# A change to a kernel

A Trainium2 kernel in raw Bass. Each change is traced through the code before it is run; then its result is given, and at the end why.

## The inputs

The reference program's inputs, by name, type and shape:

~~~text
x: float32 [64, 128, 256]
ctx_1024: float32 [64, 128, 256]
L0_xattn_Wq: float32 [256, 16]
L0_xattn_bq: float32 [16]
L0_xattn_Wout: float32 [256, 256]
L0_xattn_bout: float32 [256]
L0_ffn_w_gate: float32 [704, 256]
L0_ffn_w_up: float32 [704, 256]
L0_ffn_w_down: float32 [256, 704]
~~~

## The kernel

This version passes the check below. Parts that the changes do not touch are left out, as marked.

~~~python
from contextlib import ExitStack
import concourse.bass as bass
from concourse import mybir
ALU = mybir.AluOpType
ACT = mybir.ActivationFunctionType
AX = mybir.AxisListType
RMAX = bass.bass_isa.ReduceOp.max
F32 = mybir.dt.float32
F16 = mybir.dt.float16
BF16 = mybir.dt.bfloat16
U16 = mybir.dt.uint16
U32 = mybir.dt.uint32
P = 128
B, L, D = 64, 128, 256
DH = 16
HEADS = D // DH
FF = 704
K_TOP = 12
BLK = 16
NBX = D // BLK
NBH = FF // BLK
ROWS8 = L // HEADS
LN_EPS = 1e-5
KC = D // P
DCH = 2 * FF // P
LOCH = (FF + P - 1) // P
HALF = FF - (LOCH - 1) * P
UP = 1.0 + 2.0 ** -23
DOWN = 1.0 - 2.0 ** -23
SIXTH = UP / 6.0
TINY = 1e-12
# ... lines 32 to 34 left out
X_SCALE = 2.0 ** 11
W_TILES = 8
STEPS_A = B // W_TILES
UNITS = W_TILES // 2
GU_CH = 2 * FF // P
SEGS = [(256 * c, 256 * min(2, GU_CH - c)) for c in range(0, GU_CH, 2)] + [(256 * GU_CH + FF * j, FF) for j in range(2)]
WCOLS = 256 * GU_CH + 2 * FF
K_H, K_X, K_Q, K_S, K_W = 4, 3, 6, 2, 7
FIRST, END = -6, 68
def need(eng, sem, count):
    if not isinstance(count, int) or count > 0:
        eng.wait_ge(sem, count)
def high_half(ap):
    return ap.bitcast(U16).rearrange("p (n two) -> p n two", two=2)[:, :, 1]
def build(nc, x, ctx, wq, bq, wout, bout, w_gate, w_up, w_down, out):
    es = ExitStack()
    with es:
        def sb(name, shape, dt=F32):
            return es.enter_context(nc.sbuf_tensor(name, shape, dt))
        def sem(name):
            return es.enter_context(nc.semaphore(name))
        g_dram = nc.dram_tensor("g_scratch", [P, 2 * P], F32, kind="Internal").ap()
        w_dram = nc.dram_tensor("w_scratch", [P, 2 * P], F32, kind="Internal").ap()
        a_dram = nc.dram_tensor("a_scratch", [B * ROWS8, D], F32, kind="Internal").ap()
        xs = sb("xs", [P, B, D])
# ... lines 60 to 73 left out
        w_raw = sb("w_raw", [P, WCOLS])
        w_bm = sb("w_bm", [P, WCOLS // BLK])
        w_rs = sb("w_rs", [P, WCOLS // BLK])
        w_s = sb("w_s", [P, WCOLS // BLK])
        w_q = [sb(f"w_q_{part}", [P, WCOLS], F16) for part in ("hi", "lo")]
        w_max = sb("w_max", [P, 2])
        w_pow = sb("w_pow", [P, 2])
        w_inv = sb("w_inv", [P, 2])
        w_fac = sb("w_fac", [P, 2])
        inv_gu = sb("inv_gu", [P, 1])
        inv_out = sb("inv_out", [P, 1])
        h_fac = sb("h_fac", [P, 1])
        h_tmp = sb("h_tmp", [P, 2])
        ctx_sb = sb("ctx_sb", [P, 2, W_TILES, D])
# ... lines 88 to 141 left out
        ps = es.enter_context(nc.psum_tensor("ps", [P, 8, 512], F32))
        def bank(k):
            return ps[:, k, :]
        def bank16(k):
            return ps[:, k, :].bitcast(F16).rearrange("p (c n) -> p c n", n=P)
# ... lines 147 to 154 left out
        in_loaded = [s["in_loaded0"], s["in_loaded1"]]
        attn_loaded = [s["attn_loaded0"], s["attn_loaded1"]]
        stored = [s["stored0"], s["stored1"]]
        def pairs(eng, step, lo, hi, n0, n1):
            for i in range(lo, 2 * n0):
                step(i, i % 2)
            with eng.Fori(n0, n1) as n:
                step(n * 2, 0)
                step(n * 2 + 1, 1)
            for i in range(2 * n1, hi):
                step(i, i % 2)
        def on(i, lo, hi):
            return not isinstance(i, int) or lo <= i < hi
        def gu_out(p):
            return ps[:, 3 * p:3 * p + 3, :].rearrange("p k n -> p (k n)")
        FILLS = []
# ... lines 171 to 178 left out
        def evacuate_weights(eng, which):
            for f, (kind, part, a, b) in enumerate(FILLS):
                eng.wait_ge(s["w_tr"], f + 1)
                src = bank16(f % 4)
                if kind == "gu":
                    flat = src.rearrange("p c n -> p (c n)")
                    runs = [(0, 0, NBH), (FF, 1, 64 - NBH)] if b == 0 else [(0, 1, 2 * NBH - 64)]
                    for at, m, nb in runs:
                        b0 = 0 if b == 0 else 64 - NBH
                        dst = guT[part][:, a, m * FF:(m + 1) * FF].rearrange("p (i b) -> p b i", i=BLK)[:, b0:b0 + nb, :]
                        eng.activation(dst, flat[:, at:at + nb * BLK].rearrange("p (b i) -> p b i", i=BLK), ACT.Copy)
                else:
                    dst = (dT_hi if part == 0 else dT_lo)[:, a:a + b, :]
                    eng.activation(dst.rearrange("p c n -> p (c n)"),
                                   src.rearrange("p c n -> p (c n)")[:, 0:b * D], ACT.Copy)
                eng.drain().then_inc(s["w_ev"], 1)
        LOOP_A = (1, STEPS_A // 2)
        LOOP_B = (3, 29)
        block = es.enter_context(nc.Block())
        @block.sync
        def _(sp):
            full = FF // P
            gate_v = w_raw[:, 0:256 * full].rearrange("p (c n) -> p c n", n=D)
            sp.dma_start(gate_v, w_gate[0:full * P].rearrange("(c p) n -> p c n", p=P)).then_inc(s["w_loaded"], 16)
            mid = w_raw[:, 256 * full:256 * (full + 1)]
            sp.dma_start(mid[0:HALF], w_gate[full * P:FF]).then_inc(s["w_loaded"], 16)
            sp.dma_start(mid[HALF:P], w_up[0:P - HALF]).then_inc(s["w_loaded"], 16)
            up_v = w_raw[:, 256 * (full + 1):256 * GU_CH].rearrange("p (c n) -> p c n", n=D)
            sp.dma_start(up_v, w_up[P - HALF:FF].rearrange("(c p) n -> p c n", p=P)).then_inc(s["w_loaded"], 16)
            down_v = w_raw[:, 256 * GU_CH:WCOLS].rearrange("p (c n) -> p c n", n=FF)
            sp.dma_start(down_v, w_down.rearrange("(c p) n -> p c n", p=P)).then_inc(s["w_loaded"], 16)
            def load(i, p):
                if on(i, 2, STEPS_A):
                    sp.wait_ge(s["trc"], (i - 1) * UNITS)
                sp.dma_start(xs[:, bass.ds(i * W_TILES, W_TILES), :],
                             x[bass.ds(i * W_TILES, W_TILES)].rearrange("b l d -> l b d")).then_inc(in_loaded[p], 16)
                sp.dma_start(ctx_sb[:, p], ctx[bass.ds(i * W_TILES, W_TILES)].rearrange("b l d -> l b d")
                             ).then_inc(in_loaded[p], 16)
            load(0, 0)
            sp.dma_start(wq_sb[:, :, :], wq.rearrange("(c p) n -> p c n", p=P)).then_inc(s["small_loaded"], 16)
            sp.dma_start(bq_bc[:, :], bq.rearrange("(a n) -> a n", a=1).broadcast_to([P, DH])
                         ).then_inc(s["small_loaded"], 16)
            sp.dma_start(bout_bc[:, :], bout.rearrange("(a n) -> a n", a=1).broadcast_to([P, D])
                         ).then_inc(s["small_loaded"], 16)
            sp.dma_start(wout_sb[:, :, :], wout.rearrange("(c p) n -> p c n", p=P)).then_inc(s["small_loaded"], 16)
            load(1, 1)
            with sp.Fori(*LOOP_A) as n:
                load(n * 2, 0)
                load(n * 2 + 1, 1)
            sp.wait_ge(s["g_ev"], 2)
            sp.dma_start(g_dram, g2[:, :, :].rearrange("p a n -> p (a n)")).then_inc(s["g_io"], 16)
            sp.wait_ge(s["g_io"], 16)
            sp.dma_start(dg[:, :], bass.AP(g_dram.tensor, 0, [[2 * P + 1, P], [1, P]])).then_inc(s["g_io"], 16)
            sp.wait_ge(s["t_steps"], 11)
            sp.dma_start(w_dram, w2[:, :, :].rearrange("p a n -> p (a n)")).then_inc(s["t_io"], 16)
            sp.wait_ge(s["t_io"], 16)
            sp.dma_start(cT[:, :], bass.AP(w_dram.tensor, P, [[2 * P - 1, P], [1, P]])).then_inc(s["t_io"], 16)
            sp.wait_ge(s["t_steps"], 16)
            sp.dma_start(a_dram.rearrange("(g p) n -> p g n", p=P), a_sb[:, :, :]).then_inc(s["a_io"], 16)
            sp.wait_ge(s["a_io"], 16)
            def step(i, p):
                if on(i, -6, 58):
                    a = i + 6
                    need(sp, s["x1_done"], a - 1)
                    row = a_dram[bass.ds(a * ROWS8, ROWS8), :]
                    src = bass.AP(a_dram.tensor, row.offset, [[0, HEADS], [D, ROWS8], [1, D]])
                    sp.dma_start(attn[:, p, :], src).then_inc(attn_loaded[p], 16)
                if on(i, 4, 68):
                    j = i - 4
                    sp.wait_ge(s["f_done"], j + 1)
                    sp.dma_start(out[bass.ds(j, 1)].rearrange("a l d -> (a l) d"), ob[:, p, :]
                                 ).then_inc(stored[p], 16)
            pairs(sp, step, FIRST, END, *LOOP_B)
            sp.wait_ge(stored[0], 16 * (B // 2))
            sp.wait_ge(stored[1], 16 * (B // 2))
        @block.gpsimd
        def _(pool):
            pool.memset(ident[:], 0.0).then_inc(s["consts"], 1)
            pool.memset(ones[:], 1.0).then_inc(s["consts"], 1)
            pool.memset(zeros[:], 0.0).then_inc(s["consts"], 1)
            pool.memset(neg_half[:], -0.5)
            pool.memset(neg_one[:], -1.0)
            pool.memset(eps_sb[:], LN_EPS).then_inc(s["consts"], 1)
            pool.wait_ge(s["consts"], 4)
            pool.affine_select(out=ident[:], in_=ident[:], compare_op=ALU.not_equal, fill=1.0, base=0,
                               pattern=[[-1, P]], channel_multiplier=1).then_inc(s["consts"], 1)
            pool.wait_ge(s["consts"], 5)
            pool.tensor_copy(ident16[:], ident[:]).then_inc(s["consts"], 1)
            pool.wait_ge(s["w_steps"], 2)
            pool.partition_all_reduce(w_pow[:], w_max[:], P, RMAX).then_inc(s["w_pool"], 1)
            def w_lo(g):
                o, n = SEGS[g]
                nb = n // BLK
                pool.wait_ge(s["w_hi"], g + 1)
                if n == FF:
                    hi = w_q[0][:, o:o + n].rearrange("p (i b) -> p b i", i=BLK)
                    lo = w_q[1][:, o:o + n].rearrange("p (i b) -> p b i", i=BLK)
                    v = hb[:, g % 2, 0:n].rearrange("p (b i) -> p b i", i=BLK)
                    pool.tensor_tensor(lo, v, hi, ALU.subtract).then_inc(s["w_lo"], 1)
                else:
                    for c in range(n // 256):
                        a = o + 256 * c
                        hi = w_q[0][:, a:a + 256].rearrange("p (i b) -> p b i", i=BLK)
                        lo = w_q[1][:, a:a + 256].rearrange("p (i b) -> p b i", i=BLK)
                        v = hb[:, g % 2, 256 * c:256 * c + 256].rearrange("p (b i) -> p b i", i=BLK)
                        last = pool.tensor_tensor(lo, v, hi, ALU.subtract)
                    last.then_inc(s["w_lo"], 1)
            def rstd(mv, ve, r, nmr, width, done, base):
                pool.tensor_tensor(nmr, mv[..., 0], neg_one[:, 0:width], ALU.mult)
                pool.tensor_tensor(ve, mv[..., 1], eps_sb[:, 0:width], ALU.add).then_inc(done, 1)
                pool.wait_ge(done, base + 1)
                pool.tensor_tensor(r, ve, neg_half[:, 0:width], ALU.pow).then_inc(done, 1)
                pool.wait_ge(done, base + 2)
                pool.tensor_tensor(nmr, nmr, r, ALU.mult).then_inc(done, 1)
            def step_a(i, p):
                pool.wait_ge(s["stats"], 2 * (i + 1))
                if on(i, 2, STEPS_A):
                    pool.wait_ge(s["xn_a"], UNITS * (i - 1))
                rstd(a_mv[:, p], a_ve[:, p], a_r[:, p], a_nmr[:, p], W_TILES, s["pool_a"], 3 * i)
            def keep_v(i, p):
                pool.wait_ge(s["qk_ev"], i + 1)
                pool.tensor_copy(v_all[:, bass.ds(i, 1), :], qk[:, p, 1:2, :]).then_inc(s["v_kept"], 1)
            for g in range(len(SEGS)):
                w_lo(g)
            step_a(0, 0)
            step_a(1, 1)
            with pool.Fori(*LOOP_A) as n:
                step_a(n * 2, 0)
                keep_v(n * 2 - 2, 0)
                step_a(n * 2 + 1, 1)
                keep_v(n * 2 - 1, 1)
            keep_v(STEPS_A - 2, 0)
            keep_v(STEPS_A - 1, 1)
            def step(i, p):
                o = (p + 1) % 2
                if on(i, -4, 60):
                    a = i + 4
                    pool.wait_ge(attn_loaded[p], 16 * (a // 2 + 1) if isinstance(a, int) else 8 * (a - p) + 16)
                    pool.tensor_tensor(xs[:, bass.ds(a, 1), :], xs[:, bass.ds(a, 1), :], attn[:, p:p + 1, :],
                                       ALU.add).then_inc(s["x1_done"], 1)
                if on(i, 1, 65):
                    j = i - 1
                    pool.wait_ge(s["h_steps"], K_H * (j + 1))
                    need(pool, s["h4_steps"], K_Q * (j - 2) + 1)
                    pool.tensor_tensor(y_h[:, o, :].rearrange("p (i b) -> p i b", i=BLK),
                                       hb[:, o, :].rearrange("p (i b) -> p i b", i=BLK),
                                       h_bm[:, o, 2:3, :].broadcast_to([P, BLK, NBH]), ALU.mult).then_inc(s["yh"], 1)
                if on(i, -2, 62):
                    a = i + 2
                    pool.wait_ge(s["x4_steps"], K_Q * a + 5)
                    pool.wait_ge(s["x_sl"], a + 1)
                    need(pool, s["tb2"], a - 1)
                    pool.tensor_tensor(xq[:, p, 1, :].rearrange("p (i b) -> p i b", i=BLK),
                                       qb2[:, :].rearrange("p (i b) -> p i b", i=BLK),
                                       x_sl[:, p:p + 1, :].broadcast_to([P, BLK, NBX]), ALU.mult).then_inc(s["lox"], 1)
                if on(i, 2, 66):
                    j = i - 2
                    pool.wait_ge(s["h4_steps"], K_Q * j + 5)
                    pool.wait_ge(s["h_sl"], j + 1)
                    need(pool, s["tb2"], j + 3)
                    pool.tensor_tensor(hq[:, p, FF:2 * FF].rearrange("p (i b) -> p i b", i=BLK),
                                       qb[:, :].rearrange("p (i b) -> p i b", i=BLK),
                                       h_sl[:, p:p + 1, :].broadcast_to([P, BLK, NBH]), ALU.mult).then_inc(s["loh"], 1)
                if on(i, 1, 65):
                    j = i - 1
                    pool.wait_ge(s["h_sc"], 2 * (j + 1))
                    pool.tensor_tensor(h_sl[:, o, :], h_bm[:, o, 3, :], h_sh[:, o, :], ALU.subtract).then_inc(s["h_sl"], 1)
                if on(i, -3, 61):
                    a = i + 3
                    pool.wait_ge(s["x_steps"], K_X * (a + 1))
                    need(pool, s["x4_steps"], K_Q * (a - 2) + 1)
                    pool.tensor_tensor(y_x[:, o, :].rearrange("p (i b) -> p i b", i=BLK),
                                       xn[:, o, :].rearrange("p (b i) -> p i b", i=BLK),
                                       x_bm[:, o, 2:3, :].broadcast_to([P, BLK, NBX]), ALU.mult).then_inc(s["yx"], 1)
                    pool.wait_ge(s["x_sc"], 2 * (a + 1))
                    pool.tensor_tensor(x_sl[:, o, :], x_bm[:, o, 3, :], x_sh[:, o, :], ALU.subtract).then_inc(s["x_sl"], 1)
                if on(i, 4, 68):
                    j = i - 4
                    pool.wait_ge(s["o_ev"], j + 1)
                    need(pool, stored[p], 8 * (j - p) if not isinstance(i, int) else 16 * (j // 2))
                    pool.tensor_tensor(ob[:, p:p + 1, :], of[:, p:p + 1, :], xs[:, bass.ds(j, 1), :],
                                       ALU.add).then_inc(s["f_done"], 1)
                if on(i, -4, 60):
                    a = i + 4
                    pool.wait_ge(s["st_steps"], K_S * (a + 1))
                    need(pool, s["xn_ready"], a - 1)
                    rstd(s_mv[:, p:p + 1], s_ve[:, p], s_r[:, p], s_nmr[:, p], 1, s["pool_st"], a * 3)
            pairs(pool, step, FIRST, END, *LOOP_B)
        @block.scalar
        def _(act):
            def w_hi(g):
                o, n = SEGS[g]
                act.wait_ge(s["w_steps"], 7 + K_W * (g + 1))
                width = n if n == FF else 256
                for c in range(n // width):
                    a = o + width * c
                    last = act.activation(w_q[0][:, a:a + width].rearrange("p (i b) -> p b i", i=BLK),
                                          hb[:, g % 2, width * c:width * (c + 1)].rearrange("p (b i) -> p b i", i=BLK),
                                          ACT.Copy)
                last.then_inc(s["w_hi"], 1)
            for g in range(len(SEGS)):
                w_hi(g)
            def step_a(i, p):
                for u in range(UNITS):
                    n = i * UNITS + u
                    if u == 0:
                        act.wait_ge(s["pool_a"], 3 * (i + 1))
                    need(act, s["trx"], n - 1)
                    for t in range(2):
                        k = 2 * u + t
                        last = act.activation(a_xn[:, u % 2, t:t + 1, :], xs[:, bass.ds(i * W_TILES + k, 1), :],
                                              ACT.Identity, scale=a_r[:, p, k:k + 1], bias=a_nmr[:, p, k:k + 1])
                    last.then_inc(s["xn_a"], 1)
                    if on(n, 1, 4 * STEPS_A):
                        evac_x(n - 1, (u + 1) % 2)
            def evac_x(m, p):
                act.wait_ge(s["trx"], m + 1)
                need(act, s["proj"], m - 1)
                act.activation(a_xT[:, p].rearrange("p c n -> p (c n)"), bank(p), ACT.Copy).then_inc(s["evx"], 1)
            pairs(act, step_a, 0, STEPS_A, *LOOP_A)
            evac_x(4 * STEPS_A - 1, 1)
            act.wait_ge(s["g_done"], STEPS_A)
            act.activation(g2[:, 0, :], bank(7)[:, 0:P], ACT.Copy).then_inc(s["g_ev"], 1)
            act.activation(g2[:, 1, :], bank(7)[:, 0:P], ACT.Copy).then_inc(s["g_ev"], 1)
            evacuate_weights(act, 0)
            act.wait_ge(s["t_steps"], 7)
            act.activation(wexp[:, 0, :], corr[:, 0, 0:P], ACT.Exp, bias=nmx[:, 0:1]).then_inc(s["t_exp"], 1)
            act.preload_act_table(ACT.Silu)
            def step(i, p):
                o = (p + 1) % 2
                if on(i, 3, 67):
                    j = i - 3
                    act.wait_ge(s["tb1"], j + 1)
                    need(act, s["d_done"], j - 1)
                    act.activation(hqT[:, o, 0:8, :], bank16(6)[:, 0:8, :], ACT.Copy).then_inc(s["ev1"], 1)
                if on(i, 4, 68):
                    j = i - 4
                    act.wait_ge(s["d_done"], j + 1)
                    need(act, s["f_done"], j - 1)
                    act.activation(of[:, p, :], bank(7)[:, 0:D], ACT.Copy, scale=inv_out[:, 0:1]).then_inc(s["o_ev"], 1)
                if on(i, 1, 65):
                    j = i - 1
                    act.wait_ge(s["h_steps"], K_H * j + 3)
                    need(act, s["h4_steps"], K_Q * (j - 1))
                    need(act, s["h_sl"], j - 1)
                    act.activation(h_bm[:, o, 3, :], h_bm[:, o, 1, :], ACT.Copy, scale=h_fac[:, 0:1]).then_inc(s["h_sc"], 1)
                    act.activation(h_sh[:, o, :], h_bm[:, o, 1, :], ACT.Copy, scale=h_fac[:, 0:1]).then_inc(s["h_sc"], 1)
                if on(i, -1, 67):
                    act.wait_ge(s["tb2"], i + 2)
                    if on(i, 3, 67):
                        last = act.activation(hqT[:, o, 8:DCH, :], bank16(6)[:, 0:3, :], ACT.Copy)
                    if on(i, -1, 63):
                        need(act, s["gu_done"], i)
                        last = act.activation(xqT[:, o, :, :], bank16(6)[:, 4:8, :], ACT.Copy)
                    last.then_inc(s["ev2"], 1)
                if on(i, 0, 64):
                    act.wait_ge(s["gate_done"], i + 1)
                    need(act, s["h_steps"], K_H * (i - 2) + 1)
                    act.activation(sil[:, p, :], gu_out(p)[:, 0:FF], ACT.Silu,
                                   scale=inv_gu[:, 0:1]).then_inc(s["sil_done"], 1)
                if on(i, -3, 61):
                    a = i + 3
                    act.wait_ge(s["x_steps"], K_X * a + 2)
                    need(act, s["x4_steps"], K_Q * (a - 1))
                    need(act, s["x_sl"], a - 1)
                    act.activation(x_bm[:, o, 3, :], x_bm[:, o, 1, :], ACT.Copy, scale=X_SCALE * DOWN).then_inc(s["x_sc"], 1)
                    act.activation(x_sh[:, o, :], x_bm[:, o, 1, :], ACT.Copy, scale=X_SCALE * DOWN).then_inc(s["x_sc"], 1)
                if on(i, -4, 60):
                    a = i + 4
                    act.wait_ge(s["pool_st"], 3 * (a + 1))
                    need(act, s["yx"], a - 1)
                    act.activation(xn[:, p:p + 1, :], xs[:, bass.ds(a, 1), :], ACT.Identity,
                                   scale=s_r[:, p, 0:1], bias=s_nmr[:, p, 0:1]).then_inc(s["xn_ready"], 1)
            pairs(act, step, FIRST, END, *LOOP_B)
        @block.tensor
        def _(pe):
            pe.wait_ge(s["consts"], 6)
            pe.wait_ge(s["small_loaded"], 64)
            def project(m, p):
                u = p % UNITS
                for which, src, moved in ((0, a_xT, s["evx"]), (1, a_cT, s["evc"])):
                    pe.wait_ge(moved, m + 1)
                    for t in range(2):
                        col = which * P + (2 * u + t) * DH
                        for c in range(KC):
                            last = pe.matmul(bank(4 + p // UNITS)[:, col:col + DH], src[:, u % 2, 2 * t + c, :],
                                             wq_sb[:, c, :], start=(c == 0), stop=(c == KC - 1))
                last.then_inc(s["proj"], 1)
            def step_a(i, p):
                for u in range(UNITS):
                    n = i * UNITS + u
                    pe.wait_ge(s["xn_a"], n + 1)
                    need(pe, s["evx"], n - 1)
                    for t in range(2):
                        for c in range(KC):
                            last = pe.transpose(bank(u % 2)[:, (2 * t + c) * P:(2 * t + c + 1) * P],
                                                a_xn[:, u % 2, t, c * P:(c + 1) * P], ident[:, :])
                    last.then_inc(s["trx"], 1)
                    if u == 0:
                        pe.wait_ge(in_loaded[p], 32 * (i // 2 + 1) if isinstance(i, int) else 16 * (i - p) + 32)
                    need(pe, s["evc"], n - 1)
                    for t in range(2):
                        for c in range(KC):
                            last = pe.transpose(bank(2 + u % 2)[:, (2 * t + c) * P:(2 * t + c + 1) * P],
                                                ctx_sb[:, p, 2 * u + t, c * P:(c + 1) * P], ident[:, :])
                    last.then_inc(s["trc"], 1)
                    if u == 0 and on(i, 1, STEPS_A):
                        project(n - 1, ((p + 1) % 2) * UNITS + UNITS - 1)
                    if u > 0:
                        if u == 1:
                            need(pe, s["qk_ev"], i - 1)
                        project(n - 1, p * UNITS + u - 1)
                    if u == 2 and on(i, 1, STEPS_A):
                        transpose_qk(i - 1, (p + 1) % 2)
                    if u == 3 and on(i, 1, STEPS_A):
                        add_g(i - 1, isinstance(i, int) and i == 1, False)
            def transpose_qk(i, p):
                pe.wait_ge(s["qk_ev"], i + 1)
                for w in range(2):
                    last = pe.transpose(bank(6)[:, w * P:(w + 1) * P], qk[:, p, w, :], ident[:, :])
                last.then_inc(s["qk_tr"], 1)
            def add_g(i, first, final):
                pe.wait_ge(s["qkT_ev"], i + 1)
                pe.matmul(bank(7)[:, 0:P], qkT[:, 1, :], qkT[:, 0, :], start=first, stop=final).then_inc(s["g_done"], 1)
# ... lines 503 to 505 left out
            add_g(STEPS_A - 1, False, True)
            pe.wait_ge(s["w_lo"], len(SEGS))
            pe.wait_ge(s["evx"], 4 * STEPS_A)
            pe.wait_ge(s["evc"], 4 * STEPS_A)
            for f, (kind, part, a, b) in enumerate(FILLS):
                need(pe, s["w_ev"], f - 3)
# ... lines 512 to 533 left out
            pe.wait_ge(s["g_io"], 32)
            pe.wait_ge(s["qkT_ev"], STEPS_A)
            pe.matmul(bank(4)[:, 0:P], ones[:, :], dg[:, :], start=True, stop=True).then_inc(s["t_pe"], 1)
            pe.wait_ge(s["t_io"], 32)
            for h in range(2):
                last = pe.matmul(bank(5)[:, h * D:(h + 1) * D], cT[:, :], wout_sb[:, h, :], start=True, stop=True)
            last.then_inc(s["t_pe"], 1)
            pe.wait_ge(s["t_steps"], 12)
            pe.wait_ge(s["v_kept"], STEPS_A)
            v_rows = v_all[:, :, :].rearrange("p s (n two) -> p (s n) two", two=2)
            for g in range(4):
# ... lines 545 to 548 left out
            def gu_bank(i, p, k):
                n0, n1 = 512 * k, min(512 * (k + 1), 2 * FF)
                dst = gu_out(p)[:, n0:n1]
                for c in range(KC):
                    pe.matmul(dst, xqT[:, p, c, :], guT[0][:, c, n0:n1], start=(c == 0), stop=False)
                    pe.matmul(dst, xqT[:, p, c, :], guT[1][:, c, n0:n1], start=False, stop=False)
                    last = pe.matmul(dst, xqT[:, p, KC + c, :], guT[0][:, c, n0:n1], start=False, stop=(c == KC - 1))
                return last
            def step(i, p):
                o = (p + 1) % 2
                if on(i, 3, 67):
                    j = i - 3
                    pe.wait_ge(s["loh"], j + 1)
                    pe.wait_ge(s["h4_steps"], K_Q * (j + 1))
                    pe.wait_ge(s["ev2"], i + 1)
                    for k in range(8):
                        last = pe.transpose(bank16(6)[:, k, :], hq[:, o, k * P:(k + 1) * P], ident16[:, :])
                    last.then_inc(s["tb1"], 1)
                if on(i, 0, 64):
                    pe.wait_ge(s["ev2"], i + 1)
                    need(pe, s["h_steps"], K_H * (i - 2) + 1)
                    gu_bank(i, p, 0)
                if on(i, -1, 67):
                    if on(i, 3, 67):
                        pe.wait_ge(s["ev1"], i - 2)
                        for k in range(8, DCH):
                            last = pe.transpose(bank16(6)[:, k - 8, :], hq[:, o, k * P:(k + 1) * P], ident16[:, :])
                    else:
                        need(pe, s["ev2"], i + 1)
                    if on(i, -1, 63):
                        a = i + 1
                        pe.wait_ge(s["lox"], a + 1)
                        pe.wait_ge(s["x4_steps"], K_Q * (a + 1))
                        for k in range(4):
                            last = pe.transpose(bank16(6)[:, 4 + k, :], xq[:, o, k // 2, (k % 2) * P:(k % 2 + 1) * P],
                                                ident16[:, :])
                    last.then_inc(s["tb2"], 1)
                if on(i, 0, 64):
                    gu_bank(i, p, 1).then_inc(s["gate_done"], 1)
                    gu_bank(i, p, 2).then_inc(s["gu_done"], 1)
                if on(i, 3, 67):
                    j = i - 3
                    pe.wait_ge(s["ev2"], i + 2)
                    need(pe, s["o_ev"], j)
                    for c in range(DCH):
                        last = pe.matmul(bank(7)[:, 0:D], hqT[:, o, c, :], dT_hi[:, c, :], start=(c == 0),
                                         stop=(c == DCH - 1))
                        if c < LOCH - 1:
                            pe.matmul(bank(7)[:, 0:D], hqT[:, o, c, :], dT_lo[:, c, :], start=False, stop=False)
                        elif c == LOCH - 1:
                            pe.matmul(bank(7)[:, 0:D], hqT[0:HALF, o, c, :], dT_lo[0:HALF, c, :], start=False, stop=False)
                    last.then_inc(s["d_done"], 1)
            pe.wait_ge(s["t_steps"], 16)
            pe.wait_ge(s["w_ev"], len(FILLS))
            pairs(pe, step, FIRST, END, *LOOP_B)
        @block.vector
        def _(dve):
            ws, n_gu = s["w_steps"], 256 * GU_CH // BLK
            dve.wait_ge(s["w_loaded"], 80)
            dve.tensor_reduce(w_bm[:, :], w_raw[:, :].rearrange("p (b i) -> p b i", i=BLK), AX.X, ALU.max,
                              apply_absolute_value=True).then_inc(ws, 1)
            dve.wait_ge(ws, 1)
            dve.tensor_reduce(w_max[:, 0:1], w_bm[:, 0:n_gu], AX.X, ALU.max)
            dve.tensor_reduce(w_max[:, 1:2], w_bm[:, n_gu:], AX.X, ALU.max).then_inc(ws, 1)
            dve.tensor_scalar(w_s[:, :], w_bm[:, :], SIXTH, TINY, ALU.mult, ALU.max).then_inc(ws, 1)
            dve.wait_ge(ws, 3)
            dve.reciprocal(w_rs[:, :], w_s[:, :]).then_inc(ws, 1)
            dve.wait_ge(s["w_pool"], 1)
            dve.tensor_scalar(w_pow[:].bitcast(U32), w_pow[:].bitcast(U32), 0x7F800000, None, ALU.bitwise_and).then_inc(ws, 1)
            dve.wait_ge(ws, 5)
            dve.tensor_scalar(w_inv[:, :], w_pow[:, :], 2.0 ** -50, 2.0 ** -13, ALU.max, ALU.mult).then_inc(ws, 1)
            dve.wait_ge(ws, 6)
            dve.reciprocal(w_fac[:, :], w_inv[:, :]).then_inc(ws, 1)
            def truncate(y, n, yo):
                return dve.tensor_scalar(yo[:, 0:n], high_half(y), 1, None, ALU.bitwise_or)
            def exponent(yo, n, mg):
                return dve.tensor_scalar(mg[:, 0:n], yo[:, 0:n], EXP16, HALF16, ALU.bitwise_and, ALU.bitwise_or)
            def magic(n, mg):
                return dve.tensor_scalar(mg[:, 0:n], mg[:, 0:n], float(ONE16 | HALF16), float(MAGIC16), ALU.max, ALU.add)
            def fp4(y, n, yo, mg, rt, q, sem_, at):
                truncate(y, n, yo).then_inc(sem_, 1)
                dve.wait_ge(sem_, at + 1)
                exponent(yo, n, mg).then_inc(sem_, 1)
                dve.wait_ge(sem_, at + 2)
                magic(n, mg).then_inc(sem_, 1)
                dve.wait_ge(sem_, at + 3)
                dve.tensor_tensor(rt[:, 0:n], yo[:, 0:n].bitcast(BF16), mg[:, 0:n].bitcast(BF16), ALU.add).then_inc(sem_, 1)
                dve.wait_ge(sem_, at + 4)
                dve.tensor_tensor(q[:, 0:n], rt[:, 0:n], mg[:, 0:n].bitcast(BF16), ALU.subtract).then_inc(sem_, 1)
            base = 7
            for g, (o, n) in enumerate(SEGS):
                nb, b0 = n // BLK, o // BLK
                m = 0 if o < 256 * GU_CH else 1
                at = base + K_W * g
                blocks = "p (b i) -> p b i"
                dve.tensor_tensor(y_h[:, 0, 0:n].rearrange(blocks, i=BLK), w_raw[:, o:o + n].rearrange(blocks, i=BLK),
                                  w_rs[:, b0:b0 + nb].unsqueeze(2).broadcast_to([P, nb, BLK]), ALU.mult).then_inc(ws, 1)
                if g == 0:
                    dve.wait_ge(ws, at + 1)
                    dve.tensor_scalar(w_s[:, 0:n_gu], w_s[:, 0:n_gu], w_fac[:, 0:1], DOWN, ALU.mult, ALU.mult)
                    dve.tensor_scalar(w_s[:, n_gu:], w_s[:, n_gu:], w_fac[:, 1:2], DOWN, ALU.mult, ALU.mult)
                dve.wait_ge(ws, at + 1)
                fp4(y_h[:, 0, 0:n], n, yo, mg, rt, qb, ws, at + 1)
                dve.wait_ge(ws, at + 6)
                if g >= 2:
                    dve.wait_ge(s["w_lo"], g - 1)
                dve.tensor_tensor(hb[:, g % 2, 0:n].rearrange(blocks, i=BLK), qb[:, 0:n].rearrange(blocks, i=BLK),
                                  w_s[:, b0:b0 + nb].unsqueeze(2).broadcast_to([P, nb, BLK]), ALU.mult).then_inc(ws, 1)
            wend = base + K_W * len(SEGS)
            dve.tensor_scalar(inv_gu[:, :], w_inv[:, 0:1], 1.0 / X_SCALE, None, ALU.mult)
            dve.tensor_scalar(h_tmp[:, 0:1], w_fac[:, 0:1], w_fac[:, 0:1], 2.0 ** (-5 - 26), ALU.mult, ALU.mult).then_inc(ws, 1)
            dve.tensor_scalar(h_tmp[:, 1:2], w_inv[:, 0:1], w_inv[:, 0:1], 2.0 ** (5 + 26), ALU.mult, ALU.mult).then_inc(ws, 1)
            dve.wait_ge(ws, wend + 2)
            dve.tensor_scalar(h_fac[:, 0:1], h_tmp[:, 0:1], DOWN, None, ALU.mult)
            dve.tensor_scalar(inv_out[:, :], w_inv[:, 1:2], h_tmp[:, 1:2], None, ALU.mult).then_inc(ws, 1)
            def stats_a(i, p, t0, t1):
                if t0 == 0:
                    dve.wait_ge(in_loaded[p], 32 * (i // 2 + 1) if isinstance(i, int) else 16 * (i - p) + 32)
                    need(dve, s["pool_a"], 3 * (i - 1))
                    dve.nop(nofuse=True)
                for t in range(t0, t1):
                    last = dve.bn_stats(a_bst[:, p, t, :], xs[:, bass.ds(i * W_TILES + t, 1), :].rearrange("p a n -> p (a n)"))
                if t1 == W_TILES:
                    last.then_inc(s["stats"], 1)
                    dve.wait_ge(s["stats"], 2 * i + 1)
                    dve.nop(nofuse=True)
                    for t in range(W_TILES):
                        last = dve.bn_aggr(a_mv[:, p, t, :], a_bst[:, p, t, :])
                    last.then_inc(s["stats"], 1)
            def evac_qk(i, p):
                dve.wait_ge(s["proj"], UNITS * (i + 1))
                need(dve, s["v_kept"], i - 1)
                need(dve, s["qk_tr"], i - 1)
                dve.tensor_tensor(qk[:, p].rearrange("p w (t d) -> p (w t) d", d=DH),
                                  bank(4 + p)[:, 0:2 * P].rearrange("p (t d) -> p t d", d=DH),
                                  bq_bc[:, :].unsqueeze(1).broadcast_to([P, 2 * W_TILES, DH]), ALU.add
                                  ).then_inc(s["qk_ev"], 1)
            def evac_qkT(i):
                dve.wait_ge(s["qk_tr"], i + 1)
                need(dve, s["g_done"], i)
                dve.tensor_copy(qkT[:, :, :].rearrange("p w n -> p (w n)"), bank(6)[:, 0:2 * P]).then_inc(s["qkT_ev"], 1)
            def step_a(i, p):
                for u in range(UNITS):
                    n = i * UNITS + u
                    dve.wait_ge(s["trc"], n + 1)
                    need(dve, s["proj"], n - 1)
                    dve.tensor_copy(a_cT[:, u % 2].rearrange("p c n -> p (c n)"), bank(2 + u % 2)).then_inc(s["evc"], 1)
                    if on(i, 0, STEPS_A - 1):
                        stats_a(i + 1, (p + 1) % 2, 2 * u, 2 * u + 2)
                    if u == 0 and on(i, 1, STEPS_A):
                        evac_qk(i - 1, (p + 1) % 2)
                    if u == 2 and on(i, 1, STEPS_A):
                        evac_qkT(i - 1)
            dve.wait_ge(s["small_loaded"], 64)
            stats_a(0, 0, 0, W_TILES)
            pairs_a = (1, STEPS_A // 2 - 1)
            pairs(dve, step_a, 0, STEPS_A, *pairs_a)
            evac_qk(STEPS_A - 1, 1)
            evac_qkT(STEPS_A - 1)
            ts = s["t_steps"]
            big = 3.0e38
            dve.wait_ge(s["t_pe"], 1)
            dve.tensor_scalar(corr[:, 0, 0:P], bank(4)[:, 0:P], 1.0 / (B * DH), None, ALU.mult).then_inc(ts, 1)
            dve.memset(corr[:, 1, P:P + 4], big)
            dve.wait_ge(ts, 1)
            dve.max(top[:, 0, :], corr[:, 0, 0:P]).then_inc(ts, 1)
            dve.wait_ge(ts, 2)
            dve.match_replace(corr[:, 1, 0:P], top[:, 0, :], corr[:, 0, 0:P], -big).then_inc(ts, 1)
            dve.wait_ge(ts, 3)
            dve.max(top[:, 1, :], corr[:, 1, :]).then_inc(ts, 1)
            dve.wait_ge(ts, 4)
            dve.match_replace(corr[:, 2, :], top[:, 1, :], corr[:, 1, :], -big).then_inc(ts, 1)
            dve.wait_ge(ts, 5)
            dve.tensor_scalar(wexp[:, 1, :], corr[:, 2, 0:P], -big, None, ALU.is_equal).then_inc(ts, 1)
            dve.tensor_scalar(nmx[:, :], top[:, 0, 0:1], -1.0, None, ALU.mult).then_inc(ts, 1)
            dve.wait_ge(s["t_exp"], 1)
            dve.wait_ge(ts, 7)
            dve.tensor_tensor(wexp[:, 2, :], wexp[:, 0, :], wexp[:, 1, :], ALU.mult).then_inc(ts, 1)
            dve.wait_ge(ts, 8)
            dve.tensor_reduce(tsum[:, 0:1], wexp[:, 2, :], AX.X, ALU.add).then_inc(ts, 1)
            dve.wait_ge(ts, 9)
            dve.reciprocal(tsum[:, 1:2], tsum[:, 0:1]).then_inc(ts, 1)
            dve.wait_ge(ts, 10)
            dve.tensor_scalar(w2[:, 0, :], wexp[:, 2, :], tsum[:, 1:2], None, ALU.mult)
            dve.tensor_scalar(w2[:, 1, :], wexp[:, 2, :], tsum[:, 1:2], None, ALU.mult).then_inc(ts, 1)
            dve.wait_ge(s["t_pe"], 2)
            dve.tensor_copy(wp[:, :, :].rearrange("p h n -> p (h n)"), bank(5)).then_inc(ts, 1)
# ... lines 736 to 739 left out
            def step(i, p):
# ... lines 741 to 749 left out
                if has_h:
# ... lines 751 to 753 left out
                    dve.scalar_tensor_tensor(out=hb[:, o, :], in0=gu_out(o)[:, FF:2 * FF], scalar=inv_gu[:, 0:1],
                                             in1=sil[:, o, :], op0=ALU.mult, op1=ALU.mult).then_inc(hs, 1)
                if has_x4:
                    dve.wait_ge(s["yx"], a4 + 1)
                    truncate(y_x[:, p, :], D, yo2).then_inc(x4, 1)
                if has_h:
                    dve.wait_ge(hs, h0 + 1)
                    dve.tensor_reduce(h_bm[:, o, 0, :], hb[:, o, :].rearrange("p (i b) -> p b i", i=BLK), AX.X, ALU.max,
                                      apply_absolute_value=True).then_inc(hs, 1)
                if has_x4:
                    dve.wait_ge(x4, y0 + 1)
                    exponent(yo2, D, mg2).then_inc(x4, 1)
                if has_h:
                    dve.wait_ge(hs, h0 + 2)
                    need(dve, s["h_sc"], 2 * (j - 1))
                    dve.tensor_scalar(h_bm[:, o, 1, :], h_bm[:, o, 0, :], SIXTH, TINY, ALU.mult, ALU.max).then_inc(hs, 1)
                if has_x4:
                    dve.wait_ge(x4, y0 + 2)
                    magic(D, mg2).then_inc(x4, 1)
                if has_h:
                    dve.wait_ge(hs, h0 + 3)
                    dve.reciprocal(h_bm[:, o, 2, :], h_bm[:, o, 1, :]).then_inc(hs, 1)
                if has_x4:
                    dve.wait_ge(x4, y0 + 3)
# ... lines 778 to 788 left out
                if has_x4:
# ... lines 790 to 792 left out
                    dve.tensor_tensor(xq[:, p, 0, :].rearrange(blocks, i=BLK), qb2[:, :].rearrange(blocks, i=BLK),
                                      x_sh[:, p:p + 1, :].broadcast_to([P, BLK, NBX]), ALU.mult).then_inc(x4, 1)
                if has_h4:
                    dve.wait_ge(h4, g0 + 2)
                    magic(FF, mg).then_inc(h4, 1)
                if has_x:
                    dve.wait_ge(s["xn_ready"], a + 1)
                    dve.tensor_reduce(x_bm[:, o, 0, :], xn[:, o, :].rearrange("p (b i) -> p b i", i=BLK), AX.X, ALU.max,
                                      apply_absolute_value=True).then_inc(xst, 1)
                if has_h4:
                    dve.wait_ge(h4, g0 + 3)
                    dve.tensor_tensor(rt[:, :], yo[:, :].bitcast(BF16), mg[:, :].bitcast(BF16), ALU.add).then_inc(h4, 1)
                if has_x:
                    dve.wait_ge(xst, x0 + 1)
                    need(dve, s["yx"], a - 1)
                    need(dve, s["x_sc"], 2 * (a - 1))
                    dve.tensor_scalar(x_bm[:, o, 1, :], x_bm[:, o, 0, :], SIXTH, TINY, ALU.mult, ALU.max).then_inc(xst, 1)
                if has_h4:
                    dve.wait_ge(h4, g0 + 4)
                    need(dve, s["loh"], j4)
                    dve.tensor_tensor(qb[:, :], rt[:, :], mg[:, :].bitcast(BF16), ALU.subtract).then_inc(h4, 1)
                if has_x:
                    dve.wait_ge(xst, x0 + 2)
                    dve.reciprocal(x_bm[:, o, 2, :], x_bm[:, o, 1, :]).then_inc(xst, 1)
                if has_st:
                    dve.wait_ge(s["x1_done"], b + 1)
                    dve.nop(nofuse=True)
                    dve.bn_stats(s_bst[:, p, :], xs[:, bass.ds(b, 1), :].rearrange("p a n -> p (a n)")).then_inc(st, 1)
                if has_h4:
                    dve.wait_ge(h4, g0 + 5)
                    dve.wait_ge(s["h_sc"], 2 * (j4 + 1))
                    need(dve, s["tb2"], j4 + 3)
                    dve.tensor_tensor(hq[:, p, 0:FF].rearrange(blocks, i=BLK), qb[:, :].rearrange(blocks, i=BLK),
                                      h_sh[:, p:p + 1, :].broadcast_to([P, BLK, NBH]), ALU.mult).then_inc(h4, 1)
                if has_st:
                    dve.wait_ge(st, s0 + 1)
# ... lines 829 to 832 left out
_INS = ['x', 'ctx_1024', 'L0_xattn_Wq', 'L0_xattn_bq', 'L0_xattn_Wout', 'L0_xattn_bout', 'L0_ffn_w_gate',
        'L0_ffn_w_up', 'L0_ffn_w_down']
def kernel(**inputs):
# ... lines 836 to 841 left out
    for name in _INS:
        a = _np.ascontiguousarray(inputs[name])
        arrays[f"in_{name}_dram"] = a
        args.append(nc.dram_tensor(f"in_{name}_dram", a.shape, _mybir.dt.from_np(a.dtype), kind="ExternalInput").ap())
    args.append(nc.dram_tensor("out_0_dram", (B, L, D), _mybir.dt.float32, kind="ExternalOutput").ap())
# ... lines 847 to 850 left out
~~~

## The check

Each version is built for the chip and then run in the instruction-level simulator with its race detector on. The run must end, and the outputs must be finite and agree with the reference within bounds. A version can fail by a data race, a semaphore race, a deadlock, NaN or inf, wrong values, a read of memory that it has not written, or a refusal by the build. The simulator fills memory that was never written with NaN and refuses most reads of bytes that still belong to an earlier tile.

## Change 1, to the kernel above

~~~diff
--- before.py
+++ after.py
@@ -192,11 +192,20 @@
                     eng.activation(dst.rearrange("p c n -> p (c n)"),
                                    src.rearrange("p c n -> p (c n)")[:, 0:b * D], ACT.Copy)
                 eng.drain().then_inc(s["w_ev"], 1)
+        SEG_AT = {(0, 0): 0, (0, 2): 1, (1, 0): 2, (1, 2): 3, (6, 0): 4, (6, 2): 5, (7, 0): 6, (7, 1): 7}
         LOOP_A = (1, STEPS_A // 2)
         LOOP_B = (3, 29)
         block = es.enter_context(nc.Block())
         @block.sync
         def _(sp):
+            def load(i, p):
+                if on(i, 2, STEPS_A):
+                    sp.wait_ge(s["trc"], (i - 1) * UNITS)
+                sp.dma_start(xs[:, bass.ds(i * W_TILES, W_TILES), :],
+                             x[bass.ds(i * W_TILES, W_TILES)].rearrange("b l d -> l b d")).then_inc(in_loaded[p], 16)
+                sp.dma_start(ctx_sb[:, p], ctx[bass.ds(i * W_TILES, W_TILES)].rearrange("b l d -> l b d")
+                             ).then_inc(in_loaded[p], 16)
+            load(0, 0)
             full = FF // P
             gate_v = w_raw[:, 0:256 * full].rearrange("p (c n) -> p c n", n=D)
             sp.dma_start(gate_v, w_gate[0:full * P].rearrange("(c p) n -> p c n", p=P)).then_inc(s["w_loaded"], 16)
@@ -207,14 +216,6 @@
             sp.dma_start(up_v, w_up[P - HALF:FF].rearrange("(c p) n -> p c n", p=P)).then_inc(s["w_loaded"], 16)
             down_v = w_raw[:, 256 * GU_CH:WCOLS].rearrange("p (c n) -> p c n", n=FF)
             sp.dma_start(down_v, w_down.rearrange("(c p) n -> p c n", p=P)).then_inc(s["w_loaded"], 16)
-            def load(i, p):
-                if on(i, 2, STEPS_A):
-                    sp.wait_ge(s["trc"], (i - 1) * UNITS)
-                sp.dma_start(xs[:, bass.ds(i * W_TILES, W_TILES), :],
-                             x[bass.ds(i * W_TILES, W_TILES)].rearrange("b l d -> l b d")).then_inc(in_loaded[p], 16)
-                sp.dma_start(ctx_sb[:, p], ctx[bass.ds(i * W_TILES, W_TILES)].rearrange("b l d -> l b d")
-                             ).then_inc(in_loaded[p], 16)
-            load(0, 0)
             sp.dma_start(wq_sb[:, :, :], wq.rearrange("(c p) n -> p c n", p=P)).then_inc(s["small_loaded"], 16)
             sp.dma_start(bq_bc[:, :], bq.rearrange("(a n) -> a n", a=1).broadcast_to([P, DH])
                          ).then_inc(s["small_loaded"], 16)
@@ -264,8 +265,6 @@
                                pattern=[[-1, P]], channel_multiplier=1).then_inc(s["consts"], 1)
             pool.wait_ge(s["consts"], 5)
             pool.tensor_copy(ident16[:], ident[:]).then_inc(s["consts"], 1)
-            pool.wait_ge(s["w_steps"], 2)
-            pool.partition_all_reduce(w_pow[:], w_max[:], P, RMAX).then_inc(s["w_pool"], 1)
             def w_lo(g):
                 o, n = SEGS[g]
                 nb = n // BLK
@@ -298,15 +297,26 @@
             def keep_v(i, p):
                 pool.wait_ge(s["qk_ev"], i + 1)
                 pool.tensor_copy(v_all[:, bass.ds(i, 1), :], qk[:, p, 1:2, :]).then_inc(s["v_kept"], 1)
-            for g in range(len(SEGS)):
-                w_lo(g)
             step_a(0, 0)
+            pool.wait_ge(s["w_steps"], 2)
+            pool.partition_all_reduce(w_pow[:], w_max[:], P, RMAX).then_inc(s["w_pool"], 1)
+            w_lo(0)
             step_a(1, 1)
-            with pool.Fori(*LOOP_A) as n:
+            w_lo(1)
+            w_lo(2)
+            with pool.Fori(LOOP_A[0], LOOP_A[1] - 1) as n:
                 step_a(n * 2, 0)
                 keep_v(n * 2 - 2, 0)
                 step_a(n * 2 + 1, 1)
                 keep_v(n * 2 - 1, 1)
+            step_a(STEPS_A - 2, 0)
+            keep_v(STEPS_A - 4, 0)
+            w_lo(3)
+            w_lo(4)
+            step_a(STEPS_A - 1, 1)
+            keep_v(STEPS_A - 3, 1)
+            for g in range(5, len(SEGS)):
+                w_lo(g)
             keep_v(STEPS_A - 2, 0)
             keep_v(STEPS_A - 1, 1)
             def step(i, p):
@@ -376,8 +386,6 @@
                                           hb[:, g % 2, width * c:width * (c + 1)].rearrange("p (b i) -> p b i", i=BLK),
                                           ACT.Copy)
                 last.then_inc(s["w_hi"], 1)
-            for g in range(len(SEGS)):
-                w_hi(g)
             def step_a(i, p):
                 for u in range(UNITS):
                     n = i * UNITS + u
@@ -391,12 +399,15 @@
                     last.then_inc(s["xn_a"], 1)
                     if on(n, 1, 4 * STEPS_A):
                         evac_x(n - 1, (u + 1) % 2)
+                    if isinstance(i, int) and SEG_AT.get((i, u), 0) > 0:
+                        w_hi(SEG_AT[i, u] - 1)
             def evac_x(m, p):
                 act.wait_ge(s["trx"], m + 1)
                 need(act, s["proj"], m - 1)
                 act.activation(a_xT[:, p].rearrange("p c n -> p (c n)"), bank(p), ACT.Copy).then_inc(s["evx"], 1)
-            pairs(act, step_a, 0, STEPS_A, *LOOP_A)
+            pairs(act, step_a, 0, STEPS_A, LOOP_A[0], LOOP_A[1] - 1)
             evac_x(4 * STEPS_A - 1, 1)
+            w_hi(len(SEGS) - 1)
             act.wait_ge(s["g_done"], STEPS_A)
             act.activation(g2[:, 0, :], bank(7)[:, 0:P], ACT.Copy).then_inc(s["g_ev"], 1)
             act.activation(g2[:, 1, :], bank(7)[:, 0:P], ACT.Copy).then_inc(s["g_ev"], 1)
@@ -604,21 +615,6 @@
         @block.vector
         def _(dve):
             ws, n_gu = s["w_steps"], 256 * GU_CH // BLK
-            dve.wait_ge(s["w_loaded"], 80)
-            dve.tensor_reduce(w_bm[:, :], w_raw[:, :].rearrange("p (b i) -> p b i", i=BLK), AX.X, ALU.max,
-                              apply_absolute_value=True).then_inc(ws, 1)
-            dve.wait_ge(ws, 1)
-            dve.tensor_reduce(w_max[:, 0:1], w_bm[:, 0:n_gu], AX.X, ALU.max)
-            dve.tensor_reduce(w_max[:, 1:2], w_bm[:, n_gu:], AX.X, ALU.max).then_inc(ws, 1)
-            dve.tensor_scalar(w_s[:, :], w_bm[:, :], SIXTH, TINY, ALU.mult, ALU.max).then_inc(ws, 1)
-            dve.wait_ge(ws, 3)
-            dve.reciprocal(w_rs[:, :], w_s[:, :]).then_inc(ws, 1)
-            dve.wait_ge(s["w_pool"], 1)
-            dve.tensor_scalar(w_pow[:].bitcast(U32), w_pow[:].bitcast(U32), 0x7F800000, None, ALU.bitwise_and).then_inc(ws, 1)
-            dve.wait_ge(ws, 5)
-            dve.tensor_scalar(w_inv[:, :], w_pow[:, :], 2.0 ** -50, 2.0 ** -13, ALU.max, ALU.mult).then_inc(ws, 1)
-            dve.wait_ge(ws, 6)
-            dve.reciprocal(w_fac[:, :], w_inv[:, :]).then_inc(ws, 1)
             def truncate(y, n, yo):
                 return dve.tensor_scalar(yo[:, 0:n], high_half(y), 1, None, ALU.bitwise_or)
             def exponent(yo, n, mg):
@@ -635,11 +631,11 @@
                 dve.tensor_tensor(rt[:, 0:n], yo[:, 0:n].bitcast(BF16), mg[:, 0:n].bitcast(BF16), ALU.add).then_inc(sem_, 1)
                 dve.wait_ge(sem_, at + 4)
                 dve.tensor_tensor(q[:, 0:n], rt[:, 0:n], mg[:, 0:n].bitcast(BF16), ALU.subtract).then_inc(sem_, 1)
-            base = 7
-            for g, (o, n) in enumerate(SEGS):
+            def w_segment(g):
+                o, n = SEGS[g]
                 nb, b0 = n // BLK, o // BLK
                 m = 0 if o < 256 * GU_CH else 1
-                at = base + K_W * g
+                at = 7 + K_W * g
                 blocks = "p (b i) -> p b i"
                 dve.tensor_tensor(y_h[:, 0, 0:n].rearrange(blocks, i=BLK), w_raw[:, o:o + n].rearrange(blocks, i=BLK),
                                   w_rs[:, b0:b0 + nb].unsqueeze(2).broadcast_to([P, nb, BLK]), ALU.mult).then_inc(ws, 1)
@@ -654,13 +650,6 @@
                     dve.wait_ge(s["w_lo"], g - 1)
                 dve.tensor_tensor(hb[:, g % 2, 0:n].rearrange(blocks, i=BLK), qb[:, 0:n].rearrange(blocks, i=BLK),
                                   w_s[:, b0:b0 + nb].unsqueeze(2).broadcast_to([P, nb, BLK]), ALU.mult).then_inc(ws, 1)
-            wend = base + K_W * len(SEGS)
-            dve.tensor_scalar(inv_gu[:, :], w_inv[:, 0:1], 1.0 / X_SCALE, None, ALU.mult)
-            dve.tensor_scalar(h_tmp[:, 0:1], w_fac[:, 0:1], w_fac[:, 0:1], 2.0 ** (-5 - 26), ALU.mult, ALU.mult).then_inc(ws, 1)
-            dve.tensor_scalar(h_tmp[:, 1:2], w_inv[:, 0:1], w_inv[:, 0:1], 2.0 ** (5 + 26), ALU.mult, ALU.mult).then_inc(ws, 1)
-            dve.wait_ge(ws, wend + 2)
-            dve.tensor_scalar(h_fac[:, 0:1], h_tmp[:, 0:1], DOWN, None, ALU.mult)
-            dve.tensor_scalar(inv_out[:, :], w_inv[:, 1:2], h_tmp[:, 1:2], None, ALU.mult).then_inc(ws, 1)
             def stats_a(i, p, t0, t1):
                 if t0 == 0:
                     dve.wait_ge(in_loaded[p], 32 * (i // 2 + 1) if isinstance(i, int) else 16 * (i - p) + 32)
@@ -695,16 +684,40 @@
                     dve.tensor_copy(a_cT[:, u % 2].rearrange("p c n -> p (c n)"), bank(2 + u % 2)).then_inc(s["evc"], 1)
                     if on(i, 0, STEPS_A - 1):
                         stats_a(i + 1, (p + 1) % 2, 2 * u, 2 * u + 2)
+                    if isinstance(i, int) and (i, u) in SEG_AT:
+                        w_segment(SEG_AT[i, u])
                     if u == 0 and on(i, 1, STEPS_A):
                         evac_qk(i - 1, (p + 1) % 2)
                     if u == 2 and on(i, 1, STEPS_A):
                         evac_qkT(i - 1)
             dve.wait_ge(s["small_loaded"], 64)
             stats_a(0, 0, 0, W_TILES)
+            dve.wait_ge(s["w_loaded"], 80)
+            dve.tensor_reduce(w_bm[:, :], w_raw[:, :].rearrange("p (b i) -> p b i", i=BLK), AX.X, ALU.max,
+                              apply_absolute_value=True).then_inc(ws, 1)
+            dve.wait_ge(ws, 1)
+            dve.tensor_reduce(w_max[:, 0:1], w_bm[:, 0:n_gu], AX.X, ALU.max)
+            dve.tensor_reduce(w_max[:, 1:2], w_bm[:, n_gu:], AX.X, ALU.max).then_inc(ws, 1)
+            dve.tensor_scalar(w_s[:, :], w_bm[:, :], SIXTH, TINY, ALU.mult, ALU.max).then_inc(ws, 1)
+            dve.wait_ge(ws, 3)
+            dve.reciprocal(w_rs[:, :], w_s[:, :]).then_inc(ws, 1)
+            dve.wait_ge(s["w_pool"], 1)
+            dve.tensor_scalar(w_pow[:].bitcast(U32), w_pow[:].bitcast(U32), 0x7F800000, None, ALU.bitwise_and).then_inc(ws, 1)
+            dve.wait_ge(ws, 5)
+            dve.tensor_scalar(w_inv[:, :], w_pow[:, :], 2.0 ** -50, 2.0 ** -13, ALU.max, ALU.mult).then_inc(ws, 1)
+            dve.wait_ge(ws, 6)
+            dve.reciprocal(w_fac[:, :], w_inv[:, :]).then_inc(ws, 1)
             pairs_a = (1, STEPS_A // 2 - 1)
             pairs(dve, step_a, 0, STEPS_A, *pairs_a)
             evac_qk(STEPS_A - 1, 1)
             evac_qkT(STEPS_A - 1)
+            wend = 7 + K_W * len(SEGS)
+            dve.tensor_scalar(inv_gu[:, :], w_inv[:, 0:1], 1.0 / X_SCALE, None, ALU.mult)
+            dve.tensor_scalar(h_tmp[:, 0:1], w_fac[:, 0:1], w_fac[:, 0:1], 2.0 ** (-5 - 26), ALU.mult, ALU.mult).then_inc(ws, 1)
+            dve.tensor_scalar(h_tmp[:, 1:2], w_inv[:, 0:1], w_inv[:, 0:1], 2.0 ** (5 + 26), ALU.mult, ALU.mult).then_inc(ws, 1)
+            dve.wait_ge(ws, wend + 2)
+            dve.tensor_scalar(h_fac[:, 0:1], h_tmp[:, 0:1], DOWN, None, ALU.mult)
+            dve.tensor_scalar(inv_out[:, :], w_inv[:, 1:2], h_tmp[:, 1:2], None, ALU.mult).then_inc(ws, 1)
             ts = s["t_steps"]
             big = 3.0e38
             dve.wait_ge(s["t_pe"], 1)
~~~

### Trace

1. Hunks in order.
   - `SEG_AT` is added: eight (step, unit) keys mapped to segments 0..7.
   - SP: `load` and `load(0, 0)` move ahead of the five `w_loaded` DMAs.
   - Pool: `partition_all_reduce` moves after `step_a(0, 0)`. The `w_lo` calls are spread out, and the Fori becomes (1, 3) with steps 6 and 7 peeled.
   - ACT: the block of `w_hi` calls becomes `w_hi(SEG_AT[i, u] - 1)` inside `step_a`, with `w_hi(7)` after the last `evac_x`. Its pairs range becomes (1, 3).
   - DVE: the scale prelude moves after `stats_a(0)`. The segment loop becomes `w_segment(g)`, called from `step_a`. The `wend` group moves after `evac_qkT(7)`.
   - Buffers: `w_raw`, `w_bm`, `w_max`, `w_pow`, `w_s`, `y_h`, `hb`, `qb`, `w_q`, `xs`, `ctx_sb`. Semaphores: `w_steps`, `w_pool`, `w_hi`, `w_lo`.

2. Constants. STEPS_A = 8, UNITS = 4, GU_CH = 11. SEGS holds five of 512, one of 256 and two of 704, so eight, matching 0..7. DVE segments run at (0,0), (0,2), (1,0), (1,2), (6,0), (6,2), (7,0), (7,1). ACT skips value 0, so `w_hi(0)` runs at (0,2), `w_hi(1)` at (1,0), 2 at (1,2), 3 at (6,0), 4 at (6,2), 5 at (7,0), 6 at (7,1), and 7 at the end. All eight occur once, in order.

3. Are steps 0, 1, 6 and 7 Python ints on both engines? `pairs(act, step_a, 0, 8, 1, 3)` gives ints 0, 1, then Fori steps 2..5, then ints 6, 7. DVE uses `pairs_a` = (1, 3), the same. With the old ACT range, 6 and 7 would have been symbolic; the changed range closes that.

4. SP. The five weight DMAs still give 80 on `w_loaded`; `load(0, 0)` gives 32 on `in_loaded[0]`. `load(1, 1)` has no wait, and `load(2)` waits `trc` >= 4, after everything weights need has been issued. Every consumer waits the full count of its load's semaphore or, like ACT reading `xs`, waits for work that follows such a wait, so the new DMA order does not matter to correctness.

5. Startup cycle? DVE does `stats_a(0)` (stats = 2), then w_steps 1..4, then waits `w_pool` >= 1. Pool does `step_a(0, 0)` on stats >= 2, then waits w_steps >= 2 and reduces. Pool needs nothing from DVE beyond w_steps 2. DVE goes on to w_steps = 7, matching `at = 7 + K_W * g`.

6. Steps 0 and 1.
   - DVE (0,0): waits trc >= 1; PE needs `xn_a` >= 1, which ACT gives from pool_a >= 3. Segment 0 then brings w_steps to 14.
   - ACT (0,2): `evac_x(1)`, then `w_hi(0)` on 14. Met.
   - Pool: `w_lo(0)` on w_hi >= 1, before `step_a(1, 1)`. ACT (0,2) needs only pool_a 3, so no cycle.
   - DVE (0,2): segment 1 has no `w_lo` wait; w_steps 21. DVE (0,3) completes stats_a(1), stats = 4; pool `step_a(1, 1)` gives pool_a 6.
   - ACT (1,0): `w_hi(1)` on 21. DVE (1,0): segment 2 waits w_lo >= 1, met; w_steps 28. Pool `w_lo(1)` on w_hi 2.
   - DVE (1,2): segment 3 waits w_lo >= 2, met by `w_lo(1)`; w_steps 35. ACT (1,2): `w_hi(2)` on 28. Pool `w_lo(2)` follows before the Fori, needing only ACT step 1, for which pool_a 6 is already there.

7. Middle trip, pool Fori n = 1: `step_a(2)` needs stats 6, given at DVE (1,3), after segment 3. `keep_v(0)` needs qk_ev 1, given by DVE at (1,0) after segment 2. n = 2 gives `keep_v(2)` and `keep_v(3)`. `hb[:, 1]` holds segment 3 meanwhile; no printed phase-A line writes `hb`.

8. Steps 6 and 7, where the pool order could close a ring.
   - Pool `step_a(6)` needs stats 14 and xn_a 20 (ACT steps 0..4); then `keep_v(4)` on qk_ev 5.
   - ACT (6,0): pool_a 21, then `w_hi(3)` on 35, long met. Pool `w_lo(3)`.
   - DVE (6,0): stats_a(7) waits pool_a 18; segment 4 waits w_lo >= 3, met by `w_lo(2)`; w_steps 42. `evac_qk(5)` needs v_kept 4, given by `keep_v(3)`.
   - ACT (6,2): `w_hi(4)` on 42; pool `w_lo(4)`, ahead of `step_a(7, 1)`, which ACT (6,2) does not need.
   - DVE (6,2): segment 5 waits w_lo >= 4, met by `w_lo(3)`; w_steps 49. DVE (6,3) completes stats 16, so pool `step_a(7)` runs, then `keep_v(5)` on qk_ev 6.
   - DVE (7,0): segment 6 waits w_lo >= 5, met by `w_lo(4)`; then `evac_qk(6)` needs v_kept 5, met by `keep_v(4)`.
   - ACT (7,0): `w_hi(5)` on 49. DVE (7,1): segment 7 waits w_lo >= 6, from `w_lo(5)` on w_hi 6. Met.
   - ACT (7,1): `w_hi(6)` on 56. After `evac_x(31)`, `w_hi(7)` on 63.
   - Does `keep_v(6)` behind `w_lo(7)` stall anything? `evac_qk(7)` needs v_kept only 6, from `keep_v(5)`. PE's v_kept wait comes after the weight fills. No ring.

9. Reuse of `hb[g % 2]`. Segment g waits w_lo >= g - 1, so `w_lo(g - 2)` has read the slot, and that in turn waited for `w_hi(g - 2)`. The rule travels inside `w_segment`. Pool's read of DVE's `hb` is ordered through ACT's w_steps wait and the w_hi increment.

10. DVE same-engine dependences. The Trainium skill's vector page says back-to-back dependent ops without a wait may read stale data. Inside `w_segment` each stage keeps its `dve.wait_ge`: at+1, the four in `fp4`, then at+6. The next segment's `y_h` write comes after waits that cover the previous `truncate`. `w_s` is rescaled in segment 0 and read after at+6. The interleaved bn_stats and copies touch other named tensors.

11. Moved constants. `inv_gu`, `h_fac` and `inv_out` are now written after `evac_qkT(7)`, before the t_steps increments. w_steps is 63 = wend, then 65 for `wend + 2`. ACT reads `inv_gu` only after waiting t_steps >= 7, increments on DVE that follow those writes. DVE's own uses come after later t_steps waits.

12. PE. `pe.wait_ge(s["w_lo"], len(SEGS))` still guards the weight transposes; banks 0..3 are guarded by the evx and evc waits. ACT reaches `evacuate_weights` after g_done 8, which PE gives before that wait. DVE's first phase-B write of `hb` follows t_pe, which PE increments after w_lo 8.

13. Names. `base` and loop-level `blocks` leave DVE scope. Phase B's printed `rearrange(blocks, i=BLK)` pairs with `[P, BLK, NBH]`, so it needs the order "p (i b) -> p i b", not the removed loop's; its definition is therefore in left-out lines of DVE's part. Whether omitted allocations make phase-A tensors share bytes with the weight scratch cannot be seen; the printed declarations are separate `sb` calls.

14. Weighing. No printed line gives a race, ring or changed value. The riskiest new access is DVE's write of `hb[:, 0]` in segment 4 at (6,0), long after segment 2; `dve.wait_ge(s["w_lo"], g - 1)` with `w_lo(2)` ahead of the pool loop closes it. The forecast is a pass, with the unseen allocations as residual risk.

Verdict before the run: it passes the check (chance of passing: 88 in 100).

### Result

The version passed the check.

## Why change 1 passed

A near version deadlocked:

~~~text
DeadlockException: Deadlock detected!
simulate(): machine quiescent with 10 timeline(s) still parked — deadlock:
  Core 0: PL waits for DVE, DVE waits for PL.
  The program has branches, so an instruction said to be still to come may never run.
  Core 0: PL is stuck at I-304 (RegisterAlu, just before kernel.py:286): stats (Sem115) is 14 and must be >= 16. DVE I-3572 (BNStats, kernel.py:653) would add 1, but comes 6 instructions after I-3564, where DVE is stuck; 1 more instruction would add to it.
[cut]
~~~

From that version to this one:

~~~diff
--- before.py
+++ after.py
@@ -305,10 +305,16 @@
             w_lo(1)
             w_lo(2)
-            with pool.Fori(*LOOP_A) as n:
+            with pool.Fori(LOOP_A[0], LOOP_A[1] - 1) as n:
                 step_a(n * 2, 0)
                 keep_v(n * 2 - 2, 0)
                 step_a(n * 2 + 1, 1)
                 keep_v(n * 2 - 1, 1)
-            for g in range(3, len(SEGS)):
+            step_a(STEPS_A - 2, 0)
+            keep_v(STEPS_A - 4, 0)
+            w_lo(3)
+            w_lo(4)
+            step_a(STEPS_A - 1, 1)
+            keep_v(STEPS_A - 3, 1)
+            for g in range(5, len(SEGS)):
                 w_lo(g)
             keep_v(STEPS_A - 2, 0)
~~~

The easiest place to break is pool order around steps 6 and 7. DVE runs segment 5 at step 6, unit 2, where `dve.wait_ge(s["w_lo"], g - 1)` asks for 4, so `w_lo(3)` must have run. DVE completes step 7's statistics only at unit 3, after that wait.

In the near version, pool kept steps 2 to 7 inside `pool.Fori(*LOOP_A)` and began `w_lo(3)` only after the loop. Pool's `step_a` for step 7 waits `2 * (i + 1)` = 16 on `stats`. The message shows pool at 14 of 16, with DVE's next BNStats increment six instructions beyond I-3564, where DVE is stuck. The printed message does not name DVE's semaphore, but it says that DVE waits for PL, and of DVE's waits on pool at that place in the code only segment 5's `w_lo` >= 4 is unmet.

This version ends the loop at `LOOP_A[1] - 1` and puts `w_lo(3)` and `w_lo(4)` before `step_a(STEPS_A - 1, 1)`. `w_lo(3)` needs `w_hi` 4, which ACT gives at (6,0) from `w_steps` 35; DVE reached 35 in step 1. `w_lo(4)` needs ACT's `w_hi(4)` at (6,2) on 42, from segment 4 at (6,0). Neither needs segment 5, so the ring is open.

The deciding rule comes from the code: a producer must not wait for its consumer's signal ahead of work that this signal depends on.

The trace in hindsight. Step 8 decided it: it put `w_lo(3)` and `w_lo(4)` ahead of pool's step 7 and met DVE's wait of 4 at (6,2), exactly where the near version hung.

Step 7 is false in "no printed phase-A line writes `hb`": `w_segment` writes it in steps 0, 1, 6 and 7. The statement holds only for steps 2 to 5, which is all its argument needed.

Step 13 inferred an unseen `blocks` definition and left hidden buffer sharing open. The pass settles the name for the build, and shows no sharing fault in the simulated run. Chip behaviour was not run.

To carry over. When staged work is spread into a loop across engines, check each engine's order at the first and last trips: a wait must not stand before the work whose signal lets the other engine reach the awaited increment.
